# A change to a kernel

A Trainium2 kernel in Tile. Each change is traced through the code before it is run; then its result is given, and at the end why.

## The inputs

From the reference program:

~~~python
kernel_name = 'mk_seq_preln_d4_jaxref_r8_2510c3'
~~~

The reference program's inputs, by name, type and shape:

~~~text
L0_attn_hidden_states: float32 [8, 512, 128]
L0_attn_Wq: float32 [128, 128]
L0_attn_Wk: float32 [128, 128]
L0_attn_Wv: float32 [128, 128]
L0_attn_Wo: float32 [128, 128]
L0_ffn_Wv: float32 [128, 128]
L0_ffn_bv: float32 [128]
L0_ffn_Wg: float32 [8, 128]
L0_ffn_bg: float32 [8]
L0_ffn_Wp: float32 [8, 8, 128]
L0_ffn_alpha: float32 []
L0_ffn_g_r: float32 [8]
L0_ffn_b_r: float32 [8]
L0_ffn_g_c: float32 [8]
L0_ffn_b_c: float32 [8]
L0_ffn_W1: float32 [8, 32, 128]
L0_ffn_b1: float32 [8, 32]
L0_ffn_W2: float32 [8, 128, 32]
L0_ffn_b2: float32 [8, 128]
L1_attn_Wq: float32 [128, 128]
L1_attn_Wk: float32 [128, 128]
L1_attn_Wv: float32 [128, 128]
L1_attn_Wo: float32 [128, 128]
L1_attn_bo: float32 [128]
L1_attn_Wf: float32 [8, 64]
L1_attn_bf: float32 [64]
L1_ffn_router_w: float32 [16, 128]
L1_ffn_gate_up_proj: float32 [16, 128, 256]
L1_ffn_down_proj: float32 [16, 128, 128]
L1_ffn_shared_gate_w: float32 [512, 128]
L1_ffn_shared_up_w: float32 [512, 128]
L1_ffn_shared_down_w: float32 [128, 512]
L2_attn_WQ: float32 [128, 128]
L2_attn_WK: float32 [128, 128]
L2_attn_WV: float32 [128, 128]
L2_ffn_expert_sel: float32 [32, 128]
L2_ffn_keys: float32 [32, 128, 64]
L2_ffn_values: float32 [32, 64, 128]
L3_attn_norm1_w: float32 [128]
L3_attn_norm2_w: float32 [128]
L3_attn_dw_kernel: float32 [128, 1, 4]
L3_attn_dw_bias: float32 [128]
L3_attn_pw_w: float32 [128, 128]
L3_attn_pw_b: float32 [128]
L3_attn_x_proj_w: float32 [104, 8]
L3_attn_dt_proj_w: float32 [8, 8]
L3_attn_dt_proj_b: float32 [8]
L3_attn_A_log: float32 [16, 48]
L3_attn_out_proj_w: float32 [128, 128]
L3_attn_out_proj_b: float32 [128]
L3_attn_gate_w: float32 [256, 128]
L3_attn_up_w: float32 [256, 128]
L3_attn_down_w: float32 [128, 256]
L3_ffn_W_fc: float32 [512, 128]
L3_ffn_W_proj: float32 [128, 512]
~~~

## The kernel

This version passes the check below. Parts that the changes do not touch are left out, as marked.

~~~python
from contextlib import ExitStack
import concourse.bass as bass
import concourse.tile as tile
from concourse import mybir
from concourse._compat import with_exitstack
from concourse.masks import make_identity
F32 = mybir.dt.float32
AF = mybir.ActivationFunctionType
ALU = mybir.AluOpType
AX = mybir.AxisListType
PSUM = bass.MemoryType.PSUM
P = 128
NB = 8
S = 512
C = S // P
D = 128
T = NB * C
NH = 16
HD = 8
LOG1P = (
    1.0, -0.49999892711639404, 0.33329710364341736, -0.24951615929603577, 0.1966327428817749,
    -0.1526966691017151, 0.10543623566627502, -0.05637361481785774, 0.019542528316378593,
# ... lines 23 to 25 left out
def eight_layers(ctx: ExitStack, tc: tile.TileContext, w: dict, out: bass.AP):
    nc = tc.nc
    const = ctx.enter_context(tc.tile_pool(name="const", bufs=1))
    xpool = ctx.enter_context(tc.tile_pool(name="xpool", bufs=1))
    small = ctx.enter_context(tc.tile_pool(name="small", bufs=2))
    dram = ctx.enter_context(tc.tile_pool(name="dram", bufs=1, space=bass.MemoryType.DRAM))
    first_weights = ExitStack()
    early = first_weights.enter_context(tc.tile_pool(name="early", bufs=1))
    ident = const.tile([P, P], F32, tag="ident", name="ident")
    make_identity(nc, ident)
    minus_half = const.tile([P, T], F32, tag="minus_half", name="minus_half")
    nc.vector.memset(minus_half, -0.5)
    def groups(name, n, size):
        t = const.tile([P, n], F32, tag=name, name=name)
        nc.gpsimd.memset(t, 1.0)
        nc.gpsimd.affine_select(
            out=t, in_=t, compare_op=ALU.is_ge, fill=0.0, base=0,
            pattern=[[-size, n]], channel_multiplier=1,
        )
        nc.gpsimd.affine_select(
            out=t, in_=t, compare_op=ALU.is_ge, fill=0.0, base=size - 1,
            pattern=[[size, n]], channel_multiplier=-1,
        )
        return t
    hm = groups("hm", NH, HD)
    pm = groups("pm", 2, 64)
    rev = const.tile([P, 32], F32, tag="rev", name="rev")
# ... lines 53 to 55 left out
    X = [xpool.tile([P, C, D], F32, tag=f"x{b}", name=f"x{b}") for b in range(NB)]
    def load_x(b):
        nc.sync.dma_start(X[b], w["L0_attn_hidden_states"][b].rearrange("(c p) d -> p c d", p=P))
    def load(name, shape, src):
        t = early.tile(shape, F32, tag=name, name=name)
        nc.sync.dma_start(t, src)
        return t
    later = []
    def load_later(name, shape, src):
        t = (early if name[1] in "12" and name[:7] != "L2_ffn_" else const).tile(
            shape, F32, tag=name, name=name
        )
        later.append((t, src))
        return t
    def square(name, put=load):
        return put(name, [P, P], w[name])
    def column(name, put=load):
        return put(name, [P, 1], w[name].unsqueeze(1))
    def across(name, n, put=load):
        return put(name, [P, n], w[name].unsqueeze(0).to_broadcast([P, n]))
    load_x(0)
    a0 = {k: square(f"L0_attn_{k}") for k in ("Wq", "Wk", "Wv")}
# ... lines 78 to 81 left out
    f0_Wgp = early.tile([P, 72], F32, tag="f0_Wgp", name="f0_Wgp")
# ... lines 83 to 87 left out
    f0_g, f0_b = (early.tile([P, 2, 8], F32, tag=k, name=k) for k in ("f0_g", "f0_b"))
# ... lines 89 to 94 left out
    f0_b2 = early.tile([P, D], F32, tag="f0_b2", name="f0_b2")
# ... lines 96 to 100 left out
    a1_bf2 = early.tile([P, 1], F32, tag="a1_bf2", name="a1_bf2")
# ... lines 102 to 143 left out
    def cols(c):
        return slice(c * P, (c + 1) * P)
    def new_stats():
        state["mv"] = small.tile([P, T, 2], F32, tag="mv", name="mv")
    def stats(b, mv=None):
        mv = state["mv"] if mv is None else mv
        for c in range(C):
            st = small.tile([P, 6], F32, tag="bn", name="bn", bufs=4)
            nc.vector.bn_stats(st, X[b][:, c, :])
            nc.vector.bn_aggr(mv[:, b * C + c, :], st)
    def flipped(src, ps, dst, scale=None):
        for c in range(C):
            nc.tensor.transpose(ps[:, c, :], src[:, c, :], ident)
        flat = ps.rearrange("p c t -> p (c t)")
        if scale is None:
            nc.scalar.copy(dst, flat)
        else:
            nc.scalar.activation(dst, flat, AF.Copy, scale=scale)
    def l0_l2_attn():
        E = 8
        E1 = 16
        NS = T + E1
        I32 = mybir.dt.int32
        U32 = mybir.dt.uint32
        ROOM = NB * S
        rows_in = dram.tile([E1 * ROOM + NS * P, D], F32, tag="f1_in", name="f1_in")
        rows_out = dram.tile([NS * P, D], F32, tag="f1_out", name="f1_out")
        xT_d = [dram.tile([P, S], F32, tag=f"xT{b}", name=f"xT{b}") for b in range(NB)]
        with ExitStack() as es:
            hold = es.enter_context(tc.tile_pool(name="h1", bufs=1))
            ps = es.enter_context(tc.tile_pool(name="a0p", bufs=2, space=PSUM))
            mv0 = state["mv"]
            mv1, mv2, mv3, mv4 = (
                hold.tile([P, T, 2], F32, tag=f"mv{i}", name=f"mv{i}") for i in range(1, 5)
# ... lines 178 to 180 left out
            chosen = hold.tile([P, T, E1], F32, tag="chosen", name="chosen")
            free = hold.tile([P, E1], F32, tag="free", name="free")
# ... lines 183 to 186 left out
            place = hold.tile([P, T], F32, tag="place", name="place")
            to = hold.tile([P, T], U32, tag="to", name="to")
            before = hold.tile([P, P], F32, tag="before", name="before")
# ... lines 190 to 194 left out
            every = hold.tile([P, P], F32, tag="every", name="every")
            nc.gpsimd.memset(every, 1.0)
            def mm_tile():
                return ps.tile([P, S], F32, tag="mm", name="mm")
            def mm_four():
                return mm_tile().rearrange("p (c d) -> p c d", c=C)
            def two(name):
                return ps.tile([P, 2, S], F32, tag="two", name=name)
            def quad(q):
                return slice(32 * q, 32 * q + 32)
            def tiles(b):
                return slice(b * C, (b + 1) * C)
            def normal(b, mv, pool, tag="xn"):
                r = pool.tile([P, C], F32, tag="rstd", name="rstd", bufs=3)
# ... lines 209 to 211 left out
                xn = pool.tile([P, C, D], F32, tag=tag, name=tag, bufs=3 if tag == "xn" else 2)
# ... lines 213 to 218 left out
                xT = pool.tile([P, S], F32, tag="xT", name="xT", bufs=3)
                flipped(xn, mm_four(), xT)
                yield xn, xT
            def shared(b):
                xT = hold.tile([P, S], F32, tag="xTs", name="xTs", bufs=2)
                nc.sync.dma_start(xT, xT_d[b])
                yield True
                acc = ps.tile([P, S], F32, tag=f"o{b % 2}", name="acc", bufs=1)
                prev = None
                for k in range(4):
# ... lines 229 to 231 left out
                    act = hold.tile([P, S], F32, tag="act", name="act", bufs=2)
# ... lines 233 to 239 left out
                oT = hold.tile([P, S], F32, tag="act", name="oT", bufs=2)
# ... lines 241 to 246 left out
                yield True
            def step(gens):
                for g in list(gens):
                    if next(g, None) is None:
                        gens.remove(g)
            def in_turn(gens):
                for g in gens:
                    yield from g
            LATE = 3
            experts1 = [in_turn([shared(b) for b in range(NB - LATE)])]
            experts2 = [in_turn([shared(b) for b in range(NB - LATE, NB)])]
            with ExitStack() as es1:
                keep = es1.enter_context(tc.tile_pool(name="a0k", bufs=1))
                work = es1.enter_context(tc.tile_pool(name="a0", bufs=1))
                m4 = keep.tile([P, 4], F32, tag="m4", name="m4")
# ... lines 262 to 264 left out
                own = keep.tile([P, 4, 4, HD], F32, tag="own", name="own")
# ... lines 266 to 271 left out
                row = keep.tile([P, 4], F32, tag="row", name="row")
# ... lines 273 to 275 left out
                to_all = keep.tile([P, 4, P], F32, tag="to_all", name="to_all")
                nc.vector.tensor_copy(to_all, row.unsqueeze(2).to_broadcast([P, 4, P]))
                maxima = [keep.tile([P, C, 4, 32], F32, tag=f"mx{i}", name=f"mx{i}") for i in range(2)]
                for m in maxima:
                    nc.gpsimd.memset(m, 0.0)
                sel = keep.tile([P, 4, 32], F32, tag="sel", name="sel")
# ... lines 282 to 288 left out
                we = keep.tile([P, C, 4, 32], F32, tag="we", name="we")
                nc.gpsimd.memset(we, 0.0)
                sa = keep.tile([P, 1], F32, tag="sa", name="sa")
                nc.scalar.activation(sa, f0_al, AF.Sigmoid)
                gs = keep.tile([P, 2, E], F32, tag="gs", name="gs")
                nc.gpsimd.tensor_scalar(gs, f0_g, 1.0 / E, None, ALU.mult)
                wf = keep.tile([P, 4, 64], F32, tag="wf", name="wf")
# ... lines 296 to 299 left out
                bf4 = keep.tile([P, 4, 64], F32, tag="bf4", name="bf4")
                nc.vector.tensor_copy(bf4, a1_bf.unsqueeze(1).to_broadcast([P, 4, 64]))
                bf4 = bf4.rearrange("p h f -> p (h f)")
                one = keep.tile([P, 32], F32, tag="one", name="one")
                nc.vector.memset(one, 1.0)
                ready = {}
                def scores(b):
# ... lines 307 to 312 left out
                    qT = work.tile([P, S], F32, tag="qT", name="qT", bufs=2)
# ... lines 314 to 317 left out
                    kb = work.tile([P, 4, P], F32, tag="kb", name="kb", bufs=2)
# ... lines 319 to 322 left out
                    vq = work.tile([P, 4, 4, 32], F32, tag="vq", name="vq", bufs=3)
# ... lines 324 to 331 left out
                    for c in range(C):
# ... lines 333 to 338 left out
                        for i in range(2):
                            sm = work.tile([P, 8, P], F32, tag="sm", name="sm", bufs=2)
# ... lines 341 to 351 left out
                    mxT = work.tile([P, S], F32, tag="mxT", name="mxT", bufs=2)
# ... lines 353 to 356 left out
                def exps(b, r):
# ... lines 358 to 366 left out
                    for i in range(2):
                        e = work.tile([P, 2, S], F32, tag="eT", name="eT", bufs=4)
# ... lines 369 to 376 left out
                def add_up(b, r, i, eT):
                    if r == 0:
                        sums_of[b, i] = ps.tile([P, S], F32, tag=f"o{i}", name=f"o{i}", bufs=1)
                    o = sums_of[b, i]
                    vq = ready[b][2]
                    for q in range(4):
                        nc.tensor.matmul(
                            o[quad(q)], vq[:, q, r, :] if i == 0 else own[:, r, :],
                            eT[q // 2][:, q % 2, :], start=(r == 0), stop=(r == 3),
                        )
                def give(b):
                    ready.pop(b)
                    rd = work.tile([P, S], F32, tag="rd", name="rd", bufs=2)
                    nc.vector.reciprocal(rd, sums_of.pop((b, 1)))
                    aT = work.tile([P, S], F32, tag="aT", name="aT", bufs=2)
                    nc.vector.tensor_tensor(aT, rd, sums_of.pop((b, 0)), ALU.mult)
                    yield True
                    yield True
                    pr = mm_four()
                    for k in range(C):
                        nc.tensor.matmul(pr[:, k, :], aT[:, cols(k)], a0["Wo"], start=True, stop=True)
                    nc.vector.tensor_tensor(X[b], X[b], pr, ALU.add)
                    stats(b, mv1)
                    gates.append(experts(b))
                    yield True
                def first_max(sc, last, E=E):
                    m = work.tile([P, C], F32, tag="oh_m", name="oh_m", bufs=2)
                    nc.vector.tensor_reduce(m, sc, AX.X, ALU.max)
                    eq = work.tile([P, C, E], F32, tag=f"oh_eq{E}", name="oh_eq", bufs=2)
# ... lines 406 to 409 left out
                    f = work.tile([P, C], F32, tag="oh_f", name="oh_f", bufs=2)
                    nc.vector.tensor_reduce(f, eq, AX.X, ALU.max)
                    oh = work.tile([P, C, E], F32, tag=f"oh{E}", name="oh", bufs=4)
# ... lines 413 to 416 left out
                def experts(b):
# ... lines 418 to 422 left out
                    v = work.tile([P, S], F32, tag="v0", name="v0", bufs=2)
# ... lines 424 to 428 left out
                    rc = work.tile([P, 2, C, E], F32, tag="rc", name="rc", bufs=2)
# ... lines 430 to 432 left out
                    sq = work.tile([P, C, 64], F32, tag="sq", name="sq")
# ... lines 434 to 443 left out
                    m = work.tile([P, n], F32, tag="ln_m", name="ln_m", bufs=2)
# ... lines 445 to 448 left out
                    s2 = work.tile([P, n, E], F32, tag="ln_s", name="ln_s", bufs=2)
                    nc.vector.tensor_tensor(s2, v3, v3, ALU.mult)
                    rs = work.tile([P, n], F32, tag="ln_r", name="ln_r", bufs=2)
# ... lines 452 to 461 left out
                    s = work.tile([P, C, E], F32, tag="s", name="s", bufs=2)
# ... lines 463 to 467 left out
                    w2 = work.tile([P, C], F32, tag="w2", name="w2", bufs=2)
# ... lines 469 to 471 left out
                    w1 = work.tile([P, C], F32, tag="w1", name="w1", bufs=2)
# ... lines 473 to 483 left out
                    wT = work.tile([P, S], F32, tag="wT", name="wT")
# ... lines 485 to 487 left out
                    for k in range(2):
                        mm = mm_tile()
                        nc.tensor.matmul(mm, f0_W1[:, cols(k)], v, start=True, stop=True)
                        h = work.tile([P, S], F32, tag="h0", name="h0", bufs=2)
# ... lines 492 to 516 left out
                def features(b):
# ... lines 518 to 521 left out
                    for k in ("Wk", "Wq"):
                        mm = mm_tile()
                        nc.tensor.matmul(mm, a1[k], xT, start=True, stop=True)
                        t = work.tile([P, S], F32, tag=k, name=k)
# ... lines 526 to 533 left out
                    v = work.tile([P, C, D], F32, tag="v1", name="v1")
                    nc.scalar.copy(v, mm.rearrange("p (c d) -> p c d", c=C))
                    kf = work.tile([P, C, 4, 256], F32, tag="kf", name="kf")
# ... lines 537 to 553 left out
                    qf = work.tile([P, 4, 2, S], F32, tag="qf", name="qf")
# ... lines 555 to 574 left out
                    km = work.tile([P, 2, 4, 64], F32, tag="km", name="km")
# ... lines 576 to 579 left out
                    kt = work.tile([P, S], F32, tag="kt", name="kt")
# ... lines 581 to 591 left out
                    rd = work.tile([P, S], F32, tag="rd", name="rd", bufs=2)
                    nc.vector.tensor_scalar(rd, o[:, 1, :], 1e-6, None, ALU.max)
                    aT = work.tile([P, S], F32, tag="aT", name="aT", bufs=2)
# ... lines 595 to 606 left out
                def router(b):
# ... lines 608 to 614 left out
                    lg = work.tile([P, C, E1], F32, tag="lg", name="lg")
# ... lines 616 to 620 left out
                    sg = work.tile([P, C], F32, tag="sg", name="sg", bufs=2)
# ... lines 622 to 631 left out
                    at = work.tile([P, C, E1], F32, tag="at", name="at")
# ... lines 633 to 648 left out
                N = 8
                LEAD = 13
                early, tails, gates, linear, routers = [], [], [], [], []
                waiting = {}
                t = -LEAD
                while t < N * NB or waiting or early or tails or gates or linear or routers:
                    if (t + LEAD) % N == 0 and (t + LEAD) // N < NB:
                        early.append(scores((t + LEAD) // N))
# ... lines 657 to 667 left out
                    if s % 2 == 0:
# ... lines 669 to 673 left out
                        if old in waiting:
                            add_up(*old, 0, waiting.pop(old))
                            if old[1] == 3:
                                tails.append(give(old[0]))
# ... lines 678 to 693 left out
            with ExitStack() as es1:
                work = es1.enter_context(tc.tile_pool(name="f1", bufs=2))
                keep = es1.enter_context(tc.tile_pool(name="f1k", bufs=1))
                lo = [max(0, P * c - 32) for c in range(C)]
                rest = [min(S, P * c + 160) - lo[c] - P for c in range(C)]
                W = 192
                band = keep.tile([P, C, W], F32, tag="band", name="band")
# ... lines 701 to 711 left out
                outside = keep.tile([P, C], F32, tag="outside", name="outside")
                for c in range(C):
                    nc.gpsimd.memset(outside[:, c : c + 1], float(S - P - rest[c]))
                slot = keep.tile([P, NS], F32, tag="slot", name="slot")
# ... lines 716 to 719 left out
                first = keep.tile([P, E1], F32, tag="first", name="first")
# ... lines 721 to 724 left out
                full = keep.tile([P, E1], F32, tag="full", name="full")
                nc.vector.scalar_tensor_tensor(full, free, 127.0, first, ALU.add, ALU.subtract)
                whole = keep.tile([P, E1], I32, tag="whole", name="whole")
# ... lines 728 to 732 left out
                end = keep.tile([P, E1], F32, tag="end", name="end")
                nc.vector.tensor_tensor_scan(end, every[:, 0:E1], full, 0.0, ALU.mult, ALU.add)
                ends = keep.tile([P, NS, E1], F32, tag="ends", name="ends")
# ... lines 736 to 739 left out
                who = keep.tile([P, NS], F32, tag="who", name="who")
# ... lines 741 to 744 left out
                whose = keep.tile([P, NS], F32, tag="whose", name="whose")
                nc.vector.tensor_scalar(whose, who, E1 - 1.0, 128.0, ALU.min, ALU.mult)
                row = keep.tile([P, NS // 4, 2, 4], I32, tag="row", name="row")
                nc.vector.tensor_copy(row[:, :, 0, :], whose.rearrange("p (k j) -> p k j", j=4))
                start = keep.tile([P, NS], F32, tag="start", name="start")
# ... lines 750 to 758 left out
                def fetch(k):
                    xg = work.tile([P, 4, D], F32, tag="xg", name="xg", bufs=6)
                    wt = []
                    _, of = nc.values_load_multi_w_load_instructions(
                        row[0:1, k].rearrange("p a j -> p (a j)"), engines=(mybir.EngineType.SP,),
                        min_val=0, max_val=E1 * ROOM + NS * P - P,
                        skip_runtime_bounds_check_because="made on chip from ranks that are in range",
                    )
                    for i in range(4):
                        r = nc.s_assert_within(
                            of[i], 0, P * (E1 - 1),
                            skip_runtime_bounds_check_because="the expert's number is clamped",
                        )
                        t = work.tile([P, 3 * P], F32, tag="wt", name="wt", bufs=24)
                        nc.sync.dma_start(t, f1_tab[bass.ds(r, P), :])
                        wt.append(t)
                        nc.sync.dma_start(xg[:, i, :], rows_in[bass.ds(of[4 + i], P), :])
                    slots[k] = xg, wt
                AHEAD = 5
# ... lines 778 to 780 left out
                move = keep.tile([P, E1], F32, tag="move", name="move")
                nc.vector.tensor_tensor(move, end, full, ALU.subtract)
                nc.vector.tensor_tensor(move, move, first, ALU.subtract)
                moves = keep.tile([P, T, E1], F32, tag="moves", name="moves")
# ... lines 785 to 787 left out
                by = keep.tile([P, T], F32, tag="by", name="by")
                nc.vector.tensor_reduce(by, moves, AX.X, ALU.add)
                nc.vector.tensor_tensor(place, place, by, ALU.add)
                back_at = keep.tile([P, T], U32, tag="back_at", name="back_at")
# ... lines 792 to 796 left out
                for k in range(NS // 4):
# ... lines 798 to 801 left out
                    xgT = work.tile([P, 4, P], F32, tag="xgT", name="xgT")
# ... lines 803 to 810 left out
                    act = work.tile([P, 4, P], F32, tag="act", name="act", bufs=3)
                    nc.scalar.activation(act, g, AF.Silu)
                    nc.vector.tensor_tensor(act, act, u, ALU.mult)
                    y = ps.tile([P, S], F32, tag=f"o{k % 2}", name="y", bufs=1)
# ... lines 815 to 819 left out
                    ys = work.tile([P, 4, D], F32, tag="ys", name="ys", bufs=3)
# ... lines 821 to 823 left out
                def gather(b):
                    back = work.tile([P, C, D], F32, tag="back", name="back", bufs=4)
                    for c in range(C):
                        t = b * C + c
                        nc.gpsimd.indirect_dma_start(
                            out=back[:, c, :], out_offset=None, in_=rows_out[:, :],
                            in_offset=bass.IndirectOffsetOnAxis(ap=back_at[:, t : t + 1], axis=0),
                        )
                    backs[b] = back
                def banded(b):
# ... lines 834 to 839 left out
                    for k in ("WQ", "WK"):
                        mm = mm_tile()
                        nc.tensor.matmul(mm, a2[k], xT, start=True, stop=True)
                        t = work.tile([P, S], F32, tag=k, name=k)
# ... lines 844 to 846 left out
                    sums = work.tile([P, 16], F32, tag="sums", name="sums")
# ... lines 848 to 850 left out
                    xo = work.tile([P, 2, C], F32, tag="xo", name="xo")
                    xr = work.tile([P, C, 65], F32, tag="xr", name="xr")
# ... lines 853 to 881 left out
                    e = work.tile([P, C, W + 1], F32, tag="e", name="e")
                    mx = work.tile([P, C], F32, tag="mx", name="mx")
# ... lines 884 to 896 left out
                    v = work.tile([P, C, D], F32, tag="v", name="v")
# ... lines 898 to 904 left out
                    vr = work.tile([65, C, D], F32, tag="vr", name="vr")
# ... lines 906 to 909 left out
                    den = work.tile([P, C], F32, tag="den", name="den")
                    zero = work.tile([P, C], F32, tag="zero", name="zero")
# ... lines 912 to 931 left out
                    ea = work.tile([P, C, P], F32, tag="ea", name="ea")
                    nc.scalar.copy(ea, ta)
                    eb = work.tile([65, C, P], F32, tag="eb", name="eb")
# ... lines 935 to 937 left out
                    rd = work.tile([P, C], F32, tag="rd", name="rd")
                    nc.vector.reciprocal(rd, den)
                    yield True
                    o = ps.tile([P, S], F32, tag=f"o{b % 2}", name="o", bufs=1)
# ... lines 942 to 966 left out
    def l2_ffn_l3_attn():
        E = 32
        J = E // 2
        G = 3
        Q = 4
        with ExitStack() as es:
            keep = es.enter_context(tc.tile_pool(name="a3k", bufs=1))
            work = es.enter_context(tc.tile_pool(name="a3", bufs=2))
            ps = es.enter_context(tc.tile_pool(name="a3m", bufs=2, space=PSUM))
# ... lines 976 to 978 left out
            mv4 = small.tile([P, T, 2], F32, tag="mv4", name="mv4", bufs=1)
            def mm_tile():
                return ps.tile([P, S], F32, tag="mm", name="mm")
            def mm_four():
                return mm_tile().rearrange("p (c d) -> p c d", c=C)
            def tiles(b):
                return slice(b * C, (b + 1) * C)
            def rstd_of(mv, b):
                r = work.tile([P, C], F32, tag="rstd", name="rstd", bufs=3)
                nc.vector.tensor_scalar(r, mv[:, tiles(b), 1], 1e-5, None, ALU.add)
                nc.gpsimd.tensor_tensor(r, r, minus_half[:, 0:C], ALU.pow)
                return r
            def normal(b, mv, r, xn, engine=nc.vector):
                for c in range(C):
                    engine.tensor_scalar(
                        xn[:, c, :], X[b][:, c, :], mv[:, b * C + c, 0:1], r[:, c : c + 1],
                        ALU.subtract, ALU.mult,
                    )
            def step(gens):
                for g in list(gens):
                    if next(g, None) is None:
                        gens.remove(g)
            def finish(g):
                for _ in g:
                    pass
            wd = keep.tile([P, 2, NH, HD], F32, tag="wd", name="wd")
# ... lines 1005 to 1010 left out
            wdT = keep.tile([P, P], F32, tag="wdT", name="wdT")
            wdd = keep.tile([P, P], F32, tag="wdd", name="wdd")
            turn = keep.tile([P, P], F32, tag="turn", name="turn")
            xb = keep.tile([P, 1], F32, tag="xb", name="xb")
            nA = keep.tile([P, Q, G], F32, tag="nA", name="nA")
# ... lines 1016 to 1034 left out
            wk = keep.tile([P, 4, D], F32, tag="wk", name="wk")
            for k in range(4):
                nc.gpsimd.tensor_scalar(wk[:, k], a3_pw, a3_dw[:, k : k + 1], None, ALU.mult)
            m4 = keep.tile([P, 4], F32, tag="m4", name="m4")
# ... lines 1039 to 1041 left out
            wb = keep.tile([P, G, 2, 4, 16], F32, tag="wb", name="wb")
            q4 = groups("q4", 4, 32)
            i2 = keep.tile([P, 2], F32, tag="i2", name="i2")
            nc.gpsimd.tensor_tensor(i2, q4[:, 0:2], q4[:, 2:4], ALU.add)
            m16 = groups("m16", HD, 16)
            n4 = keep.tile([P, 4], F32, tag="n4", name="n4")
            nc.gpsimd.tensor_tensor(n4, m16[:, 0:4], m16[:, 4:8], ALU.add)
            wc = keep.tile([P, G, 4, HD], F32, tag="wc", name="wc")
# ... lines 1050 to 1063 left out
            sum_k = keep.tile([P, 2, 4, HD], F32, tag="sum_k", name="sum_k")
# ... lines 1065 to 1074 left out
            def prepare(b):
                r = rstd_of(mv3, b)
                rr = work.tile([P, C], F32, tag="rr", name="rr")
                nc.gpsimd.tensor_tensor(rr, r, r, ALU.mult)
                nc.gpsimd.tensor_tensor(rr, rr, mv3[:, tiles(b), 1], ALU.mult)
                nc.gpsimd.tensor_scalar(rr, rr, 1e-6, None, ALU.add)
                nc.gpsimd.tensor_tensor(rr, rr, minus_half[:, 0:C], ALU.pow)
                xn = work.tile([P, C, D], F32, tag="x1", name="x1", bufs=NB)
                normal(b, mv3, r, xn, nc.gpsimd)
                x1[b] = xn
                yield True
                u = work.tile([P, C, D], F32, tag="u", name="u")
                nc.gpsimd.tensor_tensor(u, xn, rr.unsqueeze(2).to_broadcast([P, C, D]), ALU.mult)
                nc.gpsimd.tensor_tensor(xn, xn, a3_ob.unsqueeze(1).to_broadcast([P, C, D]), ALU.add)
                up = work.tile([P, S + 3], F32, tag="up", name="up", bufs=1)
                nc.gpsimd.memset(up[:, 0:3], 0.0)
                yield True
                flipped(u, mm_four(), up[:, 3:], scale=a3_n1)
                yield True
                mm = mm_tile()
                for k in range(4):
                    nc.tensor.matmul(mm, wk[:, k], up[:, k : k + S], start=(k == 0), stop=(k == 3))
                xh = work.tile([P, S], F32, tag="xh", name="xh", bufs=2)
                nc.scalar.activation(xh, mm, AF.Identity, bias=xb)
                xh_d = dram.tile([P, S], F32, tag="xh_d", name="xh_d", bufs=3)
                nc.scalar.dma_start(xh_d, xh)
                yield True
                mm = mm_tile()
                nc.tensor.matmul(mm, turn, xh, start=True, stop=True)
                xt = work.tile([P, S], F32, tag="xt", name="xt", bufs=1)
                nc.scalar.copy(xt, mm)
                mm = mm_tile()
                nc.tensor.matmul(mm, wdd, xh, start=True, stop=True)
                z = work.tile([P, S], F32, tag="z", name="z", bufs=1)
                nc.scalar.activation(z, mm, AF.Abs, bias=a3_dtb)
                nc.scalar.activation(z, z, AF.Exp, scale=-1.0)
                dt = work.tile([P, S], F32, tag="dt", name="dt")
                nc.scalar.activation(dt, mm, AF.Relu, bias=a3_dtb)
                yield True
                z2 = work.tile([P, S], F32, tag="z2", name="z2", bufs=1)
                nc.gpsimd.tensor_tensor(z2, z, z, ALU.mult)
                lp = work.tile([P, S], F32, tag="lp", name="lp", bufs=1)
                nc.gpsimd.tensor_scalar(lp, z, LOG1P[9], LOG1P[8], ALU.mult, ALU.add)
                for k in range(6, -2, -2):
                    two = work.tile([P, S], F32, tag="two", name="two", bufs=1)
                    nc.gpsimd.tensor_scalar(two, z, LOG1P[k + 1], LOG1P[k], ALU.mult, ALU.add)
                    nc.gpsimd.tensor_tensor(lp, lp, z2, ALU.mult)
                    nc.gpsimd.tensor_tensor(lp, lp, two, ALU.add)
                    yield True
                nc.gpsimd.tensor_tensor(lp, lp, z, ALU.mult)
                nc.gpsimd.tensor_tensor(dt, dt, lp, ALU.add)
                du = work.tile([P, S], F32, tag="du", name="du")
                nc.gpsimd.tensor_tensor(du, dt, xt, ALU.mult)
                dt_d, du_d = (
                    dram.tile([Q, HD, 4, S], F32, tag=k, name=k, bufs=3) for k in ("dt_d", "du_d")
                )
                for d, s in ((du_d, du), (dt_d, dt)):
                    nc.gpsimd.dma_start(d.rearrange("q m j t -> (q m j) t"), s)
                rows[b] = xh_d, dt_d, du_d
                yield True
            with ExitStack() as es2:
                ffn = es2.enter_context(tc.tile_pool(name="f2", bufs=2))
                ps2 = es2.enter_context(tc.tile_pool(name="f2p", bufs=2, space=PSUM))
                ready = {}
                def first_max(sc, last):
                    m = ffn.tile([P, C], F32, tag="oh_m", name="oh_m")
                    nc.vector.tensor_reduce(m, sc, AX.X, ALU.max)
                    eq = ffn.tile([P, C, E], F32, tag="oh_eq", name="oh_eq")
# ... lines 1143 to 1148 left out
                    f = ffn.tile([P, C], F32, tag="oh_f", name="oh_f")
                    nc.vector.tensor_reduce(f, eq, AX.X, ALU.max)
                    oh = ffn.tile([P, C, E], F32, tag="oh", name="oh")
# ... lines 1152 to 1158 left out
                def route(b):
                    r = rstd_of(mv2, b)
                    yield True
                    xn = ffn.tile([P, C, D], F32, tag="xn", name="xn")
                    normal(b, mv2, r, xn)
                    yield True
                    xT = ffn.tile([P, S], F32, tag="xT", name="xT")
# ... lines 1166 to 1170 left out
                    gt = ffn.tile([P, C, E], F32, tag="gt", name="gt")
# ... lines 1172 to 1182 left out
                    gT = ffn.tile([E, S], F32, tag="gT", name="gT", bufs=1)
                    nc.scalar.copy(gT, mm[0:E].rearrange("p c t -> p (c t)"))
                    gd = dram.tile([E, S], F32, tag="gates", name="gates", bufs=3)
# ... lines 1186 to 1189 left out
                def fetch_gates(b, m):
                    gd = ready[b][1]
                    t = ffn.tile([P, 4, S], F32, tag="gate", name="gate", bufs=3)
                    for k in range(2):
                        nc.sync.dma_start(
                            t[64 * k : 64 * k + 64],
                            gd[8 * m + k : 8 * m + 8 : 2, :].unsqueeze(0).to_broadcast([64, 4, S]),
                        )
                    spread[b, m] = t
                def give_back(b, acc):
                    oT = ffn.tile([P, S], F32, tag="oT", name="oT")
                    nc.scalar.copy(oT, acc)
                    yield True
                    tr = mm_four()
                    for c in range(C):
                        nc.tensor.transpose(tr[:, c, :], oT[:, cols(c)], ident)
                    nc.vector.tensor_tensor(X[b], X[b], tr, ALU.add)
                    stats(b, mv3)
                    yield True
# ... lines 1209 to 1213 left out
                def add_up():
                    b, j, act, acc = late.pop(0)
                    nc.tensor.matmul(acc, f2_v[:, j, :], act, start=(j == 0), stop=(j == J - 1))
                    if j == J - 1:
                        side.append(give_back(b, acc))
                for b in range(NB):
# ... lines 1220 to 1222 left out
                    acc = ps2.tile([P, S], F32, tag="acc", name="acc", bufs=2)
                    for j in range(J):
# ... lines 1225 to 1231 left out
                        key = ps2.tile([P, S], F32, tag="key", name="key", bufs=4)
# ... lines 1233 to 1235 left out
                        act = ffn.tile([P, S], F32, tag="act", name="act", bufs=5)
# ... lines 1237 to 1249 left out
            with ExitStack() as es2:
                scan = es2.enter_context(tc.tile_pool(name="a3s", bufs=2))
                ps3 = es2.enter_context(tc.tile_pool(name="a3p", bufs=2, space=PSUM))
                decays = [scan.tile([P, 2, S], F32, tag=f"a{i}", name=f"a{i}", bufs=1) for i in range(4)]
                for a in decays:
                    nc.gpsimd.memset(a[:, :, 0:1], 0.0)
                ss = scan.tile([P, T], F32, tag="ss", name="ss", bufs=1)
                r2 = scan.tile([P, T], F32, tag="r2", name="r2", bufs=1)
                rows4, dts = {}, {}
                def fetch(b, q):
                    xh_d, dt_d, du_d = rows[b]
                    gx = scan.tile([P, 2, S], F32, tag="gx", name="gx", bufs=3)
                    for j in range(4):
                        nc.sync.dma_start(
                            gx[64 * (j % 2) : 64 * (j % 2) + 64, j // 2, :],
                            du_d[q, :, j].unsqueeze(1).to_broadcast([HD, HD, S]),
                        )
                    xk = scan.tile([P, S], F32, tag="xk", name="xk", bufs=4)
                    nc.sync.dma_start(
                        xk, xh_d[32 * q : 32 * q + 32].unsqueeze(0).to_broadcast([4, 32, S])
                    )
                    rows4[b, q] = xk, gx
                def fetch_dt(b, q):
                    dr = scan.tile([P, 4, S], F32, tag="dr", name="dr")
                    nc.sync.dma_start(
                        dr.rearrange("p j t -> p (j t)"),
                        rows[b][1][q].rearrange("m j t -> m (j t)")
                        .unsqueeze(1).to_broadcast([HD, 16, 4 * S]),
                    )
                    dts[b, q] = dr
                def products(b, q):
                    xk, gx = rows4[b, q]
                    nc.gpsimd.tensor_tensor(gx, gx, xk.unsqueeze(1).to_broadcast([P, 2, S]), ALU.mult)
                late = []
                zs = {}
                def give():
                    b, q, g, hs, xk = late.pop(0)
                    if g == 0:
                        zs[q] = ps3.tile([P, 2, S], F32, tag="Z", name="Z", bufs=1)
                    for j in range(4):
                        for i in range(2):
                            half = slice(64 * i, 64 * i + 64)
                            nc.tensor.matmul(
                                zs[q][32 * j : 32 * j + 32, i, :], wc[half, g, :],
                                hs[j // 2][half, j % 2, :], start=(g == 0), stop=(g == G - 1),
                            )
                    if g < G - 1:
                        return
                    z = zs.pop(q)
                    zx = scan.tile([P, 2, S], F32, tag=f"zx{q}", name=f"zx{q}", bufs=1)
                    nc.vector.tensor_tensor(zx, z, xk.unsqueeze(1).to_broadcast([P, 2, S]), ALU.mult)
                    zs["x", q] = zx
                    if q == Q - 1:
                        side.append(rest(b, [zs["x", k] for k in range(Q)]))
                def rest(b, zx):
# ... lines 1305 to 1312 left out
                    ys = scan.tile([P, S], F32, tag="ys", name="ys", bufs=1)
# ... lines 1314 to 1325 left out
                    u = scan.tile([P, C, D], F32, tag="u2", name="u2", bufs=1)
# ... lines 1327 to 1332 left out
                    hT = scan.tile([P, S], F32, tag="hT", name="hT", bufs=1)
# ... lines 1334 to 1336 left out
                    for k in range(2):
                        gt = mm_tile()
                        nc.tensor.matmul(gt, a3_g[:, cols(k)], hT, start=True, stop=True)
                        act = scan.tile([P, S], F32, tag="act", name="act", bufs=2)
# ... lines 1341 to 1357 left out
                    yield True
                order = [(b, q) for b in range(NB) for q in range(Q)]
                fetch(0, 0)
                fetch_dt(0, 0)
                products(0, 0)
                fetch(0, 1)
                def neurons(b, after):
                    other = after and b % 2
                    def room(tag, alt):
                        if other:
                            return scan.tile([P, 2, S], F32, tag=alt, name=alt, bufs=1)[:, 0]
                        return work.tile([P, S], F32, tag=tag, name=tag, bufs=1)
                    r = work.tile([P, C], F32, tag="rstd", name="rstd", bufs=3)
                    nc.gpsimd.tensor_scalar(r, mv4[:, tiles(b), 1], 1e-5, None, ALU.add)
                    nc.gpsimd.tensor_tensor(r, r, minus_half[:, 0:C], ALU.pow)
                    xn = work.tile([P, C, D], F32, tag="u", name="u")
                    normal(b, mv4, r, xn, nc.gpsimd)
                    yield True
                    xT = work.tile([P, S], F32, tag="xh", name="xh", bufs=2)
# ... lines 1377 to 1379 left out
                    for k in range(4):
                        if not after:
                            mm = mm_tile()
                        elif k % 2 == 0:
                            pair = ps3.tile([P, 2, S], F32, tag="bx", name="bx")
# ... lines 1385 to 1388 left out
                        if other:
                            if k % 2 == 0:
                                hp = scan.tile([P, 2, S], F32, tag="h", name="h", bufs=6)
                            t = hp[:, k % 2]
                        else:
                            tag = ("dt", "du")[k % 2]
                            t = work.tile([P, S], F32, tag=tag, name=tag)
# ... lines 1396 to 1401 left out
                    for c in range(C):
                        for k in range(4):
# ... lines 1404 to 1406 left out
                            )
                        if c == 1 and not after:
                            yield True
                    ny = room("xt", "zx0")
                    nc.scalar.activation(ny, o.rearrange("p c d -> p (c d)"), AF.Copy, scale=-1.0)
                    yield True
                    cnt = room("two", "zx1")
                    xf = X[b].rearrange("p c d -> p (c d)")
                    if after:
                        nc.vector.tensor_scalar(cnt, ny, -1.0, None, ALU.is_lt)
                        n = ny
                        for k in range(4):
                            t = room("z", "zx2")
                            nc.vector.scalar_tensor_tensor(t, n, 0.9, ny, ALU.mult, ALU.add)
                            n2 = room(("z2", "lp")[k % 2], ("zx3", "a0")[k % 2])
                            nc.vector.scalar_tensor_tensor(n2, n, -1.0, t, ALU.is_lt, ALU.add)
                            nc.vector.scalar_tensor_tensor(cnt, n2, -1.0, cnt, ALU.is_lt, ALU.add)
                            n = n2
                        nc.vector.scalar_tensor_tensor(xf, cnt, 0.2, xf, ALU.mult, ALU.add)
                    else:
                        n, hit = room("z", "zx2"), room("z2", "zx3")
                        nc.gpsimd.tensor_scalar(cnt, ny, -1.0, None, ALU.is_lt)
                        nc.gpsimd.tensor_scalar(n, ny, 0.9, None, ALU.mult)
                        nc.gpsimd.tensor_tensor(n, n, ny, ALU.add)
                        yield True
                        nc.gpsimd.tensor_tensor(n, n, cnt, ALU.add)
                        for k in range(4):
                            nc.gpsimd.tensor_scalar(hit, n, -1.0, None, ALU.is_lt)
                            nc.gpsimd.tensor_tensor(cnt, cnt, hit, ALU.add)
                            yield True
                            if k < 3:
                                nc.gpsimd.tensor_scalar(n, n, 0.9, None, ALU.mult)
                                nc.gpsimd.tensor_tensor(n, n, ny, ALU.add)
                                nc.gpsimd.tensor_tensor(n, n, hit, ALU.add)
                                yield True
                        nc.gpsimd.tensor_scalar(cnt, cnt, 0.2, None, ALU.mult)
                        nc.gpsimd.tensor_tensor(xf, xf, cnt, ALU.add)
# ... lines 1444 to 1446 left out
                for b in range(NB):
                    if b < NB - 2:
                        side.append(prepare(b + 2))
                    for q in range(Q):
                        if b >= NB - 2 and q % 2 == 0:
                            side.append(neurons(2 * (b - NB + 2) + q // 2, False))
                        xk, gx = rows4.pop((b, q))
                        dr = dts.pop((b, q))
                        nxt = order[4 * b + q + 1 : 4 * b + q + 3]
                        for g in range(G):
                            hs = []
                            for j in range(2):
                                bx = ps3.tile([P, 2, S], F32, tag="bx", name="bx")
# ... lines 1460 to 1471 left out
                                h = scan.tile([P, 2, S], F32, tag="h", name="h", bufs=6)
# ... lines 1473 to 1487 left out
                side.append(neurons(4, True))
                side.append(neurons(5, True))
                while side:
                    step(side)
                side.append(neurons(6, True))
                side.append(neurons(7, True))
                while side:
                    step(side)
    def square_sums(xn, ss, b, work):
        for c in range(C):
            junk = work.tile([P, D], F32, tag="junk", name="junk")
            t = b * C + c
            nc.scalar.activation(junk, xn[:, c, :], AF.Square, accum_out=ss[:, t : t + 1])
# ... lines 1501 to 1506 left out
_SWAPPED = {
# ... lines 1508 to 1513 left out
def _laid_out(name, a):
# ... lines 1515 to 1527 left out
    if name in ("L1_attn_Wf", "L3_attn_x_proj_w", "L3_attn_dt_proj_w"):
        a = np.tile(a, (NH, 1))
    elif name == "L3_attn_dt_proj_b":
        a = np.tile(np.tile(a.reshape(2, 1, 4), (1, 4, 1)).reshape(32), 4)
    elif name == "L3_attn_x_proj_c":
        a = np.tile(a.reshape(3, 16, HD).transpose(1, 0, 2), (8, 1, 1))
    elif name == "L3_attn_A_log":
        a = np.tile(a.reshape(4, 4, 3, 16).transpose(1, 3, 0, 2).reshape(64, 4, 3), (2, 1, 1))
    return np.ascontiguousarray(a)
def kernel(**inputs):
# ... lines 1538 to 1542 left out
    inputs = {k: np.asarray(v) for k, v in inputs.items()}
# ... lines 1544 to 1547 left out
    for name, value in inputs.items():
        a = _laid_out(name, value)
        arrays[f"in_{name}"] = a
        args[name] = nc.dram_tensor(
            f"in_{name}", a.shape, mybir.dt.from_np(a.dtype), kind="ExternalInput"
        ).ap()
    out = nc.dram_tensor("out", (NB, S, D), F32, kind="ExternalOutput").ap()
# ... lines 1555 to 1559 left out
~~~

## The check

Each version is built for the chip and then run in the instruction-level simulator with its race detector on. The run must end, and the outputs must be finite and agree with the reference within bounds. A version can fail by a data race, a semaphore race, a deadlock, NaN or inf, wrong values, a read of memory that it has not written, or a refusal by the build. The simulator fills memory that was never written with NaN and refuses most reads of bytes that still belong to an earlier tile. Tile gives a tile its slot at its first write; tiles of one tag take their slots in the order in which the code first writes them, while other ready work may be reordered; a deadlock over slots is found when the kernel is built.

## Change 1, to the kernel above

~~~diff
--- before.py
+++ after.py
@@ -998,6 +998,9 @@
                 for g in list(gens):
                     if next(g, None) is None:
                         gens.remove(g)
+            def in_turn(gens):
+                for g in gens:
+                    yield from g
             def finish(g):
                 for _ in g:
                     pass
@@ -1355,18 +1358,18 @@
                             )
                     nc.vector.tensor_tensor(X[b], X[b], o, ALU.add)
                     stats(b, mv4)
+                    given.add(b)
                     yield True
                 order = [(b, q) for b in range(NB) for q in range(Q)]
                 fetch(0, 0)
                 fetch_dt(0, 0)
                 products(0, 0)
                 fetch(0, 1)
-                def neurons(b, after):
-                    other = after and b % 2
-                    def room(tag, alt):
-                        if other:
-                            return scan.tile([P, 2, S], F32, tag=alt, name=alt, bufs=1)[:, 0]
-                        return work.tile([P, S], F32, tag=tag, name=tag, bufs=1)
+                inputs = {}
+                given = set()
+                def layer_3b(b, after):
+                    while b not in given:
+                        yield True
                     r = work.tile([P, C], F32, tag="rstd", name="rstd", bufs=3)
                     nc.gpsimd.tensor_scalar(r, mv4[:, tiles(b), 1], 1e-5, None, ALU.add)
                     nc.gpsimd.tensor_tensor(r, r, minus_half[:, 0:C], ALU.pow)
@@ -1386,7 +1389,7 @@
                         else:
                             mm = pair[:, 1]
                         nc.tensor.matmul(mm, f3_fc[:, cols(k)], xT, start=True, stop=True)
-                        if other:
+                        if after and b % 2:
                             if k % 2 == 0:
                                 hp = scan.tile([P, 2, S], F32, tag="h", name="h", bufs=6)
                             t = hp[:, k % 2]
@@ -1407,40 +1410,49 @@
                             )
                         if c == 1 and not after:
                             yield True
-                    ny = room("xt", "zx0")
+                    ny = work.tile([P, S], F32, tag="x1", name="x1", bufs=NB)
                     nc.scalar.activation(ny, o.rearrange("p c d -> p (c d)"), AF.Copy, scale=-1.0)
-                    yield True
-                    cnt = room("two", "zx1")
+                    inputs[b] = ny
+                    yield True
+                def neurons(b):
+                    ny = inputs.pop(b)
+                    cnt, t = (
+                        scan.tile([P, 2, S], F32, tag=k, name=k, bufs=1)[:, 0] for k in ("zx0", "zx1")
+                    )
+                    nc.vector.tensor_scalar(cnt, ny, -1.0, None, ALU.is_lt)
+                    n = ny
+                    for k in range(4):
+                        nc.vector.scalar_tensor_tensor(t, n, 0.9, ny, ALU.mult, ALU.add)
+                        n2 = scan.tile([P, 2, S], F32, tag=f"zx{2 + k % 2}", name="n", bufs=1)[:, 0]
+                        nc.vector.scalar_tensor_tensor(n2, n, -1.0, t, ALU.is_lt, ALU.add)
+                        nc.vector.scalar_tensor_tensor(cnt, n2, -1.0, cnt, ALU.is_lt, ALU.add)
+                        n = n2
                     xf = X[b].rearrange("p c d -> p (c d)")
-                    if after:
-                        nc.vector.tensor_scalar(cnt, ny, -1.0, None, ALU.is_lt)
-                        n = ny
-                        for k in range(4):
-                            t = room("z", "zx2")
-                            nc.vector.scalar_tensor_tensor(t, n, 0.9, ny, ALU.mult, ALU.add)
-                            n2 = room(("z2", "lp")[k % 2], ("zx3", "a0")[k % 2])
-                            nc.vector.scalar_tensor_tensor(n2, n, -1.0, t, ALU.is_lt, ALU.add)
-                            nc.vector.scalar_tensor_tensor(cnt, n2, -1.0, cnt, ALU.is_lt, ALU.add)
-                            n = n2
-                        nc.vector.scalar_tensor_tensor(xf, cnt, 0.2, xf, ALU.mult, ALU.add)
-                    else:
-                        n, hit = room("z", "zx2"), room("z2", "zx3")
-                        nc.gpsimd.tensor_scalar(cnt, ny, -1.0, None, ALU.is_lt)
-                        nc.gpsimd.tensor_scalar(n, ny, 0.9, None, ALU.mult)
-                        nc.gpsimd.tensor_tensor(n, n, ny, ALU.add)
+                    nc.vector.scalar_tensor_tensor(xf, cnt, 0.2, xf, ALU.mult, ALU.add)
+                def slow_neurons(b):
+                    while b not in inputs:
                         yield True
-                        nc.gpsimd.tensor_tensor(n, n, cnt, ALU.add)
-                        for k in range(4):
-                            nc.gpsimd.tensor_scalar(hit, n, -1.0, None, ALU.is_lt)
-                            nc.gpsimd.tensor_tensor(cnt, cnt, hit, ALU.add)
+                    ny = inputs.pop(b)
+                    n, hit, cnt = (
+                        work.tile([P, S], F32, tag=k, name=k, bufs=1) for k in ("z", "z2", "two")
+                    )
+                    nc.gpsimd.tensor_scalar(cnt, ny, -1.0, None, ALU.is_lt)
+                    nc.gpsimd.tensor_scalar(n, ny, 0.9, None, ALU.mult)
+                    nc.gpsimd.tensor_tensor(n, n, ny, ALU.add)
+                    yield True
+                    nc.gpsimd.tensor_tensor(n, n, cnt, ALU.add)
+                    for k in range(4):
+                        nc.gpsimd.tensor_scalar(hit, n, -1.0, None, ALU.is_lt)
+                        nc.gpsimd.tensor_tensor(cnt, cnt, hit, ALU.add)
+                        yield True
+                        if k < 3:
+                            nc.gpsimd.tensor_scalar(n, n, 0.9, None, ALU.mult)
+                            nc.gpsimd.tensor_tensor(n, n, ny, ALU.add)
                             yield True
-                            if k < 3:
-                                nc.gpsimd.tensor_scalar(n, n, 0.9, None, ALU.mult)
-                                nc.gpsimd.tensor_tensor(n, n, ny, ALU.add)
-                                nc.gpsimd.tensor_tensor(n, n, hit, ALU.add)
-                                yield True
-                        nc.gpsimd.tensor_scalar(cnt, cnt, 0.2, None, ALU.mult)
-                        nc.gpsimd.tensor_tensor(xf, xf, cnt, ALU.add)
+                            nc.gpsimd.tensor_tensor(n, n, hit, ALU.add)
+                    nc.gpsimd.tensor_scalar(cnt, cnt, 0.2, None, ALU.mult)
+                    xf = X[b].rearrange("p c d -> p (c d)")
+                    nc.gpsimd.tensor_tensor(xf, xf, cnt, ALU.add)
                     yield True
                 side = []
                 n = 0
@@ -1449,7 +1461,11 @@
                         side.append(prepare(b + 2))
                     for q in range(Q):
                         if b >= NB - 2 and q % 2 == 0:
-                            side.append(neurons(2 * (b - NB + 2) + q // 2, False))
+                            side.append(layer_3b(2 * (b - NB + 2) + q // 2, False))
+                        if (b, q) == (NB - 2, 2):
+                            side.append(slow_neurons(0))
+                        if (b, q) == (NB - 1, Q - 1):
+                            side.append(in_turn([slow_neurons(k) for k in (1, 2)]))
                         xk, gx = rows4.pop((b, q))
                         dr = dts.pop((b, q))
                         nxt = order[4 * b + q + 1 : 4 * b + q + 3]
@@ -1485,14 +1501,15 @@
                                     fetch(*nxt[1])
                             step(side)
                 give()
-                side.append(neurons(4, True))
-                side.append(neurons(5, True))
-                while side:
+                side += [layer_3b(4, True), layer_3b(5, True)]
+                done = 3
+                while side or done < NB:
                     step(side)
-                side.append(neurons(6, True))
-                side.append(neurons(7, True))
-                while side:
-                    step(side)
+                    if done in inputs:
+                        neurons(done)
+                        done += 1
+                        if done in (4, 5):
+                            side.append(layer_3b(done + 2, True))
     def square_sums(xn, ss, b, work):
         for c in range(C):
             junk = work.tile([P, D], F32, tag="junk", name="junk")
~~~

### Trace

1. Hunks in order.
 - `in_turn` is added to `l2_ffn_l3_attn`: it chains generators and touches no memory.
 - `rest` gains `given.add(b)` after `stats(b, mv4)`.
 - `room` and `other` go; `inputs` and `given` are new. The first half of the old `neurons` becomes `layer_3b`, gated by `while b not in given`.
 - `if other` becomes `if after and b % 2`, choosing tag `h` or tags `dt`/`du`.
 - `ny` moves to work tag `x1`, `[P, S]`, `bufs=NB`.
 - The new `neurons(b)` is a plain function on VectorE with scan tags `zx0` to `zx3`. `slow_neurons(b)` is a GpSimd generator with work tags `z`, `z2`, `two`.
 - The main loop appends `layer_3b` at the old places, `slow_neurons(0)` at (6, 2), and the chain 1, 2 at (7, 3).
 - The tail runs `done` from 3 to 8 and adds `layer_3b(6)` and `layer_3b(7)` as it goes.

2. Names. `rest` uses `given`, a closure variable bound before any generator steps: `given = set()` precedes `side = []`. `inputs` is bound likewise. Parts of `layer_3b` are left out; the printed uses of `other` are both replaced. `n` inside both neuron routines is local, so the outer `n = 0` is untouched.

3. Tag `x1`: shape and count. `xn` there is `[P, C, D]`, 4 x 128 x 4 = 2048 bytes; `ny` is 512 x 4 = 2048 bytes. There are eight slots, so no space is added. `prepare(7)` is appended at b = 5 and writes its `x1` in its first step, making tiles 0 to 7. `layer_3b(0)` is appended at (6, 0), so `ny` 0 is the ninth tile and needs one release.

4. Can `ny` wait for ever on an `x1` slot? The reads of `x1[b]` in `rest` are partly left out. `given.add(b)` stands after the residual add and stats, just before the last printed `yield True`. `layer_3b(b)` cannot write anything before that, so the traced work of `rest(b)` precedes `ny` b. For b = 0 the slot came free long before. For b = 4 `x1[4]` is released even if `rest(7)` still holds `x1[7]`. For b = 7 the gate waits for `rest(7)`, which is in `side` and gets stepped. No `ny` needs a tile whose reader depends on that `ny`.

5. Who writes `ny` before it is read? `nc.scalar.activation(ny, o...)` fills all 512 columns, then `inputs[b] = ny`. `slow_neurons` holds on `while b not in inputs`, and the tail tests `if done in inputs`. Each b is popped once: 0, 1, 2 by the slow form, 3 to 7 by the fast one. That covers all eight sequences with no repeat. The cross-engine wait from ScalarE to VectorE or GpSimd comes from the tile dependency on `ny`.

6. Arithmetic of the slow form. `cnt = ny < -1`, `n = 1.9 ny + cnt`, then four rounds of `hit`, with `n = 0.9 n + ny + hit` in the first three. These are the removed lines with one yield moved between two adds. `hit` is not rewritten until the next round, after `nc.gpsimd.tensor_tensor(n, n, hit, ALU.add)`. `cnt` is scaled by 0.2 once and added to `X[b]`. The values are unchanged.

7. Arithmetic of the fast form. `t = 0.9 n + ny`, `n2 = (n < -1) + t`, `cnt = (n2 < -1) + cnt`: the same recurrence as the removed `after` branch. `t` is now one tile in `zx1`, rewritten each round; its reader `n2` is traced before the next write. Round 0 writes `zx2`, round 1 `zx3`, round 2 a new `zx2` tile. Round 0's `n` has its last readers in round 1, and round 2 reads `zx3`. Round 3 reads `zx2` while writing `zx3`, whose old tile was last read in round 2. A single slot per tag therefore suffices, and all operands are `[P, S]` F32 in SBUF, legal for VectorE.

8. Does `neurons(3)` collide with `rest(7)`, which gets the four `zx` tiles from the final `give()`? If `rest(7)` has reads left when `neurons(3)` is traced, the first write of `zx0` must wait for them. `rest(7)` works on `X[7]` and `neurons(3)` on `X[3]` and `ny` 3, so `rest(7)` has no dependence back. The body of `rest` is partly left out, but no printed line makes a cycle; later ready work may be placed first.

9. Tags `z`, `z2`, `two`, one slot each, are shared with `prepare`. The printed yields of `prepare` are five before the polynomial, four in it (k = 6, 4, 2, 0) and one final: ten. With `step(side)` once per g, b = 5 gives 12 steps, so `prepare(7)` ends before b = 6. `slow_neurons(0)` enters at step 6 counted from (6, 0). It has 1 + 2 + 2 + 2 + 1 + 1 = 9 yields once its input exists. Its successor chain enters at step 21. Even with about eight steps in `layer_3b(0)` it ends near 17, and `in_turn` keeps 1 and 2 apart. A late overlap would make the new tile wait on instructions that do not need it.

10. Tail concurrency. Old code drained sequences 4 and 5 before starting 6 and 7. Now 6 may start one pass after 4, if `inputs[3]` is ready at once. Tags `dt` and `du` have two slots each, and an even sequence takes all four for k = 0 to 3. Question: can 6 take a slot before 4 has all of its own? Whether the k loop yields when `after` is set is left out (lines 1396 to 1401). If it does not yield, 4 writes all four before 6 begins, since 4 stands earlier in `side` and is ahead. If it yielded at each k, k = 0 of 6 could fall before k = 2 of 4 and the slots would lock. The printed `if c == 1 and not after: yield True` shows yields being withheld for `after`, but does not settle the loop. `layer_3b(3)` also delays 6: appended at (7, 2), it has six steps before the tail.

11. Other shared slots there. `u` has two: 4 and 5 write first, and 6 waits for the flip of 4, traced before it in the list. `xh` is the same, freed by the fc matmuls of 4. `bx` has two PSUM slots; a pair of 6 may wait for a `dt` slot freed by the output matmuls of 4, whose own pairs stand earlier. `h` has six slots; 5 and 7 need two each, and 7 enters only after `inputs[4]`. The `mm` slots of flips empty into `xT`.

12. Loop end. `done` runs 3, 4 (append 6), 5 (append 7), then up to 8. Key 8 never appears, so the loop ends when `side` is empty. `layer_3b(7)` needs `7 in given`, met by `rest(7)`. Nothing spins without a stepping partner.

13. Weighing. Every value has a producer and the recurrence is intact. The riskiest new access is `ny` in tag `x1`, closed by `while b not in given` against `given.add(b)`. What is left is the staggered start of `layer_3b(6)` on `dt`/`du`, which would be a slot deadlock at build only if an unprinted yield exists. The forecast is that the version passes.

Verdict before the run: it passes the check (chance of passing: 80 in 100).

### Result

The version passed the check.

## Why change 1 passed

A near version read memory that it had not written, or went out of bounds:

~~~text
RuntimeError: Attempt to read data for sbuf tensor mv4_7134 (id: 1152) accessed memory that's uninitialized
~~~

From that version to this one:

~~~diff
--- before.py
+++ after.py
@@ -1359,4 +1359,5 @@
                     nc.vector.tensor_tensor(X[b], X[b], o, ALU.add)
                     stats(b, mv4)
+                    given.add(b)
                     yield True
                 order = [(b, q) for b in range(NB) for q in range(Q)]
@@ -1366,5 +1367,8 @@
                 fetch(0, 1)
                 inputs = {}
+                given = set()
                 def layer_3b(b, after):
+                    while b not in given:
+                        yield True
                     r = work.tile([P, C], F32, tag="rstd", name="rstd", bufs=3)
                     nc.gpsimd.tensor_scalar(r, mv4[:, tiles(b), 1], 1e-5, None, ALU.add)
@@ -1460,5 +1464,7 @@
                             side.append(layer_3b(2 * (b - NB + 2) + q // 2, False))
                         if (b, q) == (NB - 2, 2):
-                            side.append(in_turn([slow_neurons(k) for k in range(3)]))
+                            side.append(slow_neurons(0))
+                        if (b, q) == (NB - 1, Q - 1):
+                            side.append(in_turn([slow_neurons(k) for k in (1, 2)]))
                         xk, gx = rows4.pop((b, q))
                         dr = dts.pop((b, q))
~~~

`layer_3b(b)` opens by reading `mv4[:, tiles(b), 1]`. Only `stats(b, mv4)` in `rest(b)` writes those columns. Tile orders a read after writes already traced, so the generator holding the read must be stepped after the one that writes; this follows from the code and the message.

The old tail drained `side`, with `rest(7)` in it, before it appended `neurons(6, True)` and `neurons(7, True)`. The new tail drops that drain. `layer_3b(6)` is appended once `inputs[3]` exists and `layer_3b(7)` once `inputs[4]` exists, while `rest(7)`, queued by the final `give()`, may still have steps left.

`while b not in given: yield True` stands before the read, and `given.add(b)` stands after `stats(b, mv4)`. The read is therefore traced later whatever number of yields `rest` has. `rest(7)` keeps being stepped by `while side or done < NB`, so the gate opens.

The near version lacks exactly these lines, and its message names `mv4`, the tile they guard. Likely b = 7, since the message gives no columns and the yields of `rest` are partly left out. It also starts all three slow sequences at `(NB - 2, 2)`, but `slow_neurons` reads no `mv4`, so that difference does not explain the message.

On a chip. No chip run of this version is shown, and a pass in the simulator leaves that open.

The trace in hindsight. The forecast was right, but the gate was credited with the wrong access. Step 13 is false in "The riskiest new access is `ny` in tag `x1`": the exposed one is the read `mv4[:, tiles(b), 1]`, as the near run shows. Step 12, "`layer_3b(7)` needs `7 in given`, met by `rest(7)`", checks that the gate ends, not what it protects; no step traces `mv4` from writer to reader.

The counts hold on recount: ten yields in `prepare`, nine in `slow_neurons`, entries at steps 6 and 21, six steps for `layer_3b(3)`. The pass settles the doubts of steps 8, 10 and 11 about `zx`, `dt`/`du` and the shared slots as far as the build goes. Steps 8 and 10 rested on left-out lines, and step 9's "about eight steps" was a guess.

To carry over. When a change removes a drain between interleaved generators or starts one earlier, list each tile that generator reads from another and find the line that makes the writer be traced first, starting with its first read.
